# A change to a kernel

A Trainium2 kernel in raw Bass for eight cores. Each change is traced through the code before it is run; then its result is given, and at the end why.

## The inputs

From the reference program:

~~~python
kernel_name = 'mk_conv_seq_d1_conv_nhwc512_d753d5'
_drawn_inputs = setup_inputs
def setup_inputs(seed: int = 0):
    np.random.seed(seed)
    _w = jnp.asarray
    def _rec_inputs():
        import jax
        import jax.numpy as jnp
        _gk = jax.random.key(seed)
        x = -9.26e-05 + 0.9999 * jax.random.normal(jax.random.fold_in(_gk, 1), (8, 96, 96, 512), jnp.float32)
        return x
    x = _rec_inputs()
    def _L0_conv_setup():
        import jax, jax.numpy as jnp
        import numpy as np
        NEG_INF = -1e+30
        def _cc_attention(q, k, v):
            B, H, W, _ = q.shape
            sv = jnp.einsum('bhwc,bgwc->bhwg', q, k)
            eye = jnp.eye(H, dtype=bool)[:, None, :]
            sv = jnp.where(eye, NEG_INF, sv)
            sh = jnp.einsum('bhwc,bhuc->bhwu', q, k)
            a = jax.nn.softmax(jnp.concatenate([sv, sh], axis=-1), axis=-1)
            av, ah = (a[..., :H], a[..., H:H + W])
            yv = jnp.einsum('bhwg,bgwc->bhwc', av, v)
            yh = jnp.einsum('bhwu,bhuc->bhwc', ah, v)
            return yv + yh
        key = jax.random.key(seed)
        ks = jax.random.split(key, 7)
        B, H, W, C = (8, 96, 96, 512)
        c = C // 8
        s = lambda n: 1.0 / np.sqrt(n)
        return {'x': jax.random.normal(ks[0], (B, H, W, C), jnp.float32), 'Wq': jax.random.normal(ks[1], (C, c), jnp.float32) * s(C), 'bq': jnp.zeros((c,), jnp.float32), 'Wk': jax.random.normal(ks[2], (C, c), jnp.float32) * s(C), 'bk': jnp.zeros((c,), jnp.float32), 'Wv': jax.random.normal(ks[3], (C, C), jnp.float32) * s(C), 'bv': jnp.zeros((C,), jnp.float32), 'gamma': jnp.float32(0.5)}
    _L0_conv_all = _L0_conv_setup()
    _L0_conv_in = {k: v for k, v in _L0_conv_all.items() if k in ('Wq', 'bq', 'Wk', 'bk', 'Wv', 'bv', 'gamma', )}
    del _L0_conv_all
    return {
        "x": x,
        "L0_conv_Wq": _L0_conv_in["Wq"],
        "L0_conv_bq": _L0_conv_in["bq"],
        "L0_conv_Wk": _L0_conv_in["Wk"],
        "L0_conv_bk": _L0_conv_in["bk"],
        "L0_conv_Wv": _L0_conv_in["Wv"],
        "L0_conv_bv": _L0_conv_in["bv"],
        "L0_conv_gamma": _L0_conv_in["gamma"],
    }
def setup_inputs(seed=0):
    import zlib
    import numpy as np
    out = dict(_drawn_inputs(seed))
    spreads = {'L0_conv_bq': (0.0, 0.1), 'L0_conv_bk': (0.0, 0.1), 'L0_conv_bv': (0.0, 0.1)}
    factors = {}
    for name, (base, spread) in spreads.items():
        noise = np.random.default_rng([zlib.crc32(name.encode()), seed]).standard_normal(out[name].shape)
        drawn = base * np.exp(spread * noise) if base else spread * noise
        out[name] = jnp.asarray(drawn.astype(out[name].dtype))
    for name, factor in factors.items():
        out[name] = (out[name] * factor).astype(out[name].dtype)
    return out
~~~

## The kernel

This version passes the check below.

~~~python
import concourse.bass as bass
from concourse import mybir
from contextlib import ExitStack
FP32 = mybir.dt.float32
FP32R = mybir.dt.float32r
BF16 = mybir.dt.bfloat16
ALU = mybir.AluOpType
ACT = mybir.ActivationFunctionType
AX = mybir.AxisListType
NEG_INF = -1e30
P = 128
R = 4
S = 3
CHUNK = 2
DMA_SCRATCH = 1024
LOW_BASE, SBUF_BASE, SBUF_END = DMA_SCRATCH + 128, 16512, 229344
def pipeline(count, steps):
    leads = [lead for lead, _ in steps]
    for t in range(-max(leads), count - min(leads)):
        for lead, step in steps:
            if 0 <= t + lead < count:
                step(t + lead)
def within(step, first, end):
    return lambda i: step(i) if first <= i < end else None
class Place:
    def __init__(self, nc, offset, end):
        self.nc, self.offset, self.end = nc, offset, end
    def tensor(self, name, shape, dtype=FP32):
        size = 4
        for n in shape[1:]:
            size *= n
        t = self.nc.alloc_sbuf_tensor_at(name, shape, dtype, offset=self.offset)
        self.offset += (size + 31) // 32 * 32
        assert self.offset <= self.end, (name, self.offset, self.end)
        return t
def criss_cross_attention(nc, x, xt, w_kq_in, b_kq, w_v_in, b_v, gamma, out):
    H, W, C = x.shape
    GR, _, KC, TOK = xt.shape
    D = w_kq_in.shape[2] // 2
    assert H == W and 2 * D == P and C == KC * P and TOK == R * W and GR * R == H
    L = W
    GC = W // S
    chunks = [range(1)] + [range(i, min(i + CHUNK, GC)) for i in range(1, GC, CHUNK)]
    CH = len(chunks)
    chunk_of = {i: j for j, steps in enumerate(chunks) for i in steps}
    SC = S * CHUNK
    XC = 8
    XR = 2 * R
    XA, HL, QR, PC = 6, 4, 4, 3
    PADS = 6 + XC
    FIRST = 2
    BIAS = GR // 3
    LATE = GR - 5
    EARLY = GC - 6
    FIRST_W_V = GC - KC
    assert FIRST <= XA
    e_scratch = nc.dram_tensor("row_exps", (GR, W, R * L), FP32, kind="Internal").ap()
    kq_at = SBUF_BASE + 4 * KC * H * W
    free_at = kq_at + 4 * H * W
    mixed = Place(nc, SBUF_BASE, kq_at).tensor("mixed", [P, KC, W, H])
    kq = Place(nc, kq_at, free_at).tensor("kq", [P, H * W])
    keep = Place(nc, free_at, SBUF_END)
    ident = keep.tensor("ident", [P, P])
    factor = keep.tensor("factor", [H, W])
    factor_t = keep.tensor("factor_t", [W, H])
    bias_kq = keep.tensor("bias_kq", [P, 1])
    bias_out = keep.tensor("bias_out", [P, KC])
    gam = keep.tensor("gam", [P, 1])
    a = Place(nc, SBUF_BASE, kq_at)
    xa = [a.tensor(f"xa{i}", [P, KC, TOK]) for i in range(XA)]
    xa_hi = [a.tensor(f"xa_hi{i}", [P, KC, TOK], FP32R) for i in range(HL)]
    xa_lo = [a.tensor(f"xa_lo{i}", [P, KC, TOK], FP32R) for i in range(HL)]
    q_rows = [a.tensor(f"q_rows{i}", [D, TOK]) for i in range(QR)]
    e_rows = [a.tensor(f"e_rows{i}", [W, R, L]) for i in range(GR)]
    idle = a.tensor("idle", [P, 512], BF16)
    w_kq_raw = a.tensor("w_kq_raw", [P, KC, P])
    w_kq = [a.tensor(f"w_kq_{part}", [P, KC, P], FP32R) for part in ("hi", "lo")]
    low = Place(nc, LOW_BASE, SBUF_BASE)
    xc_low = [low.tensor(f"xc{i}", [P, C]) for i in range(2 * S, XC)]
    w_v_raw = low.tensor("w_v_raw", [P, KC, C])
    k_cols = [low.tensor(f"k_cols{i}", [P, S, H]) for i in range(2)]
    b = Place(nc, keep.offset, SBUF_END)
    xc = [b.tensor(f"xc{i}", [P, C]) for i in range(S)]
    q_cols = [b.tensor(f"q_cols{i}", [P, S, H]) for i in range(2)]
    xc += [b.tensor(f"xc{i}", [P, C]) for i in range(S, 2 * S)] + xc_low
    pt_cols = [b.tensor(f"pt_cols{i}", [P, S * H]) for i in range(2)]
    p_cols = [b.tensor(f"p_cols{i}", [H, SC, L]) for i in range(PC)]
    per_query = b.tensor("per_query", [H, 8, 2, SC])
    nmax_col, nmax, gap, sum_col, shrink, row_part, total, inv = (
        [per_query[:, i, j, :] for j in range(2)] for i in range(8))
    diag = b.tensor("diag", [L, L])
    nmax_row = b.tensor("nmax_row", [W, H])
    sum_row = b.tensor("sum_row", [W, H])
    nmax_row_t = b.tensor("nmax_row_t", [H, W])
    sum_row_t = b.tensor("sum_row_t", [H, W])
    c = Place(nc, kq_at, free_at)
    xr = [c.tensor(f"xr{i}", [W, C]) for i in range(R)]
    w_v = [c.tensor(f"w_v_{part}", [P, KC, C], FP32R) for part in ("hi", "lo")]
    e_in = [c.tensor(f"e_in{i}", [W, R, L]) for i in range(2)]
    pt_rows = [c.tensor(f"pt_rows{i}", [L, TOK]) for i in range(2)]
    mix_hi = [c.tensor("mix_hi0", [P, KC, TOK], FP32R)]
    c = Place(nc, keep.offset, SBUF_END)
    xr += [c.tensor(f"xr{i}", [W, C]) for i in range(R, XR)]
    assert XR - R == S + 1 and 4 * C <= 2 * 4 * S * H
    c.offset = keep.offset + S * 4 * C + 2 * 4 * S * H
    mix_hi.append(c.tensor("mix_hi1", [P, KC, TOK], FP32R))
    xo = [c.tensor(f"xo{i}", [P, KC, TOK]) for i in range(2)]
    low = Place(nc, LOW_BASE, SBUF_BASE)
    mix_sum = [low.tensor(f"mix_sum{i}", [P, KC, TOK]) for i in range(2)]
    mix_lo = [nc.alloc_sbuf_tensor_at(f"mix_lo{i}", [P, KC, TOK], FP32R, offset=LOW_BASE + 4 * i * KC * TOK)
              for i in range(2)]
    ctx = ExitStack()
    bank = [ctx.enter_context(nc.psum_tensor(f"bank{i}", [P, 512], FP32)) for i in range(8)]
    A_KQ, A_S, IDLE_A = (0, 1, 4), (2, 3, 7), 5
    B_Z, B_PT, B_S, B_NMAX, B_SUM, B_F = (0, 1, 2), 3, (4, 5), 6, 7, 7
    C_Z, C_PT, C_Y = (6, 0, 1, 7), 3, (4, 5, 2)
    def sem(name):
        return ctx.enter_context(nc.semaphore(name))
    def sems(name, n):
        return [sem(f"{name}{i}") for i in range(n)]
    w_kq_loaded = sem("w_kq_loaded")
    w_kq_hi_made = sem("w_kq_hi_made")
    w_kq_lo_made = sem("w_kq_lo_made")
    bias_kq_loaded = sem("bias_kq_loaded")
    w_v_loaded = sems("w_v_loaded", KC)
    bias_out_loaded = sem("bias_out_loaded")
    gam_loaded = sem("gam_loaded")
    bias_out_made = sem("bias_out_made")
    wv_hi_made = sem("wv_hi_made")
    wv_lo_made = sem("wv_lo_made")
    idle_made = sem("idle_made")
    zeroed = sem("zeroed")
    consts_made = sem("consts_made")
    padded = sem("padded")
    xa_first_loaded = sems("xa_first_loaded", FIRST * KC)
    xa_loaded = sems("xa_loaded", XA)
    hi_act_made = sem("hi_act_made")
    hi_dve_made = sem("hi_dve_made")
    lo_dve_made = sem("lo_dve_made")
    lo_pool_made = sem("lo_pool_made")
    kq_made = sem("kq_made")
    kq_kept = sem("kq_kept")
    q_rows_made = sem("q_rows_made")
    row_scores_made = sem("row_scores_made")
    row_max_made = sem("row_max_made")
    row_exps_made = sem("row_exps_made")
    row_exps_kept = sem("row_exps_kept")
    nmax_turned = sem("nmax_turned")
    nmax_t_made = sem("nmax_t_made")
    sum_turned = sem("sum_turned")
    sum_t_made = sem("sum_t_made")
    xc_loaded = sems("xc_loaded", XC)
    q_cols_made = sem("q_cols_made")
    k_cols_made = sem("k_cols_made")
    col_scores_made = sem("col_scores_made")
    col_scores_masked = sem("col_scores_masked")
    col_max_made = sem("col_max_made")
    joint_max_made = sem("joint_max_made")
    gap_made = sem("gap_made")
    col_exps_made = sem("col_exps_made")
    shrink_made = sem("shrink_made")
    row_part_made = sem("row_part_made")
    total_made = sem("total_made")
    inv_made = sem("inv_made")
    p_cols_made = sem("p_cols_made")
    factor_made = sem("factor_made")
    p_cols_turned = sem("p_cols_turned")
    pt_cols_made = sem("pt_cols_made")
    col_mixed = sems("col_mixed", S)
    col_kept = sems("col_kept", S)
    factor_turned = sem("factor_turned")
    factor_t_made = sem("factor_t_made")
    e_in_loaded = sems("e_in_loaded", 2)
    xr_loaded = sems("xr_loaded", XR)
    p_rows_made = sem("p_rows_made")
    p_rows_turned = sem("p_rows_turned")
    pt_rows_made = sem("pt_rows_made")
    row_mixed = sems("row_mixed", R)
    row_added = sem("row_added")
    mix_hi_made = sem("mix_hi_made")
    mix_lo_made = sem("mix_lo_made")
    projected = sem("projected")
    xo_loaded = sems("xo_loaded", 2)
    out_made = sem("out_made")
    stored = sems("stored", 2)
    HI_CUT, LO_CUT = 896, 1024
    HI_ACT, HI_DVE, LO_DVE, LO_POOL = slice(0, HI_CUT), slice(HI_CUT, KC * TOK), slice(0, LO_CUT), slice(LO_CUT, KC * TOK)
    def flat(tile):
        return tile[:, :, :].rearrange("c k t -> c (k t)")
    def pieces(g, share):
        return [slice(k * TOK, (k + 1) * TOK) for k in range(KC)] if g < FIRST else [share]
    def split_count(g, k, from_first):
        return KC * g + k + 1 if g < FIRST else (KC * FIRST if from_first else 0) + g - FIRST + 1
    def wait_xa(eng, g, k):
        if g < FIRST:
            eng.wait_ge(xa_first_loaded[KC * g + k], 16)
        else:
            eng.wait_ge(xa_loaded[g % XA], (g // XA + (g % XA >= FIRST)) * 16)
    def wait_hi(eng, g, k):
        if g < FIRST or k * TOK < HI_CUT:
            eng.wait_ge(hi_act_made, split_count(g, k, True))
        if g >= FIRST and (k + 1) * TOK > HI_CUT:
            eng.wait_ge(hi_dve_made, split_count(g, k, False))
    def wait_lo(eng, g, k):
        if g < FIRST or k * TOK < LO_CUT:
            eng.wait_ge(lo_dve_made, split_count(g, k, True))
        if g >= FIRST and (k + 1) * TOK > LO_CUT:
            eng.wait_ge(lo_pool_made, split_count(g, k, False))
    def chunk_cols(j):
        return slice(chunks[j].start * S, chunks[j].stop * S)
    def in_chunk(i, s):
        return (i - chunks[chunk_of[i]].start) * S + s
    def chunk_size(j):
        return len(chunks[j]) * S
    def mixed_col(i, s):
        return mixed[:, :, i * S + s, :]
    def mixed_bank(s):
        return bank[B_Z[s]][:, 0:KC * H].rearrange("c (k h) -> c k h", k=KC)
    block = ctx.enter_context(nc.Block())
    @block.sync
    def _(sp):
        sp.dma_start(w_kq_raw[:, :, :], w_kq_in).then_inc(w_kq_loaded, 16)
        for k in range(KC):
            sp.dma_start(xa[0][:, k, :], xt[0][:, k, :]).then_inc(xa_first_loaded[k], 16)
        sp.dma_start(bias_kq[:, :], b_kq).then_inc(bias_kq_loaded, 16)
        def load_xa(g):
            if g >= XA:
                for k in range(KC):
                    wait_lo(sp, g - XA, k)
            if 0 < g < FIRST:
                for k in range(KC):
                    sp.dma_start(xa[g][:, k, :], xt[g][:, k, :]).then_inc(xa_first_loaded[KC * g + k], 16)
            if g >= FIRST:
                sp.dma_start(xa[g % XA][:, :, :], xt[g]).then_inc(xa_loaded[g % XA], 16)
            if g == BIAS:
                sp.dma_start(gam[:, :], gamma.rearrange("(o n) -> o n", o=1).to_broadcast([P, 1])).then_inc(gam_loaded, 16)
                sp.dma_start(bias_out[:, :], b_v).then_inc(bias_out_loaded, 16)
        def wait_col_mixed(n):
            sp.wait_ge(col_mixed[n % S], n // S + 1)
        def load_xc(i, s):
            n = i * S + s
            if n >= XC:
                wait_col_mixed(n - XC)
            sp.dma_start(xc[n % XC][0:H, :], x[:, n, :]).then_inc(xc_loaded[n % XC], 16)
        def keep_exps(g):
            sp.wait_ge(row_exps_made, g + 1)
            sp.dma_start(e_scratch[g], e_rows[g][:, :, :].rearrange("w r l -> w (r l)")).then_inc(row_exps_kept, 16)
        def load_w_v(k):
            sp.dma_start(w_v_raw[:, k, :], w_v_in[:, k, :]).then_inc(w_v_loaded[k], 16)
        for g in range(GR):
            load_xa(g)
        for k in range(KC):
            load_w_v(k)
        for g in range(GR):
            if g >= GR - 2:
                for s in range(S):
                    load_xc(g - (GR - 2), s)
            keep_exps(g)
        def load_row(g, r):
            n = g * R + r
            if g >= 2:
                sp.wait_ge(row_mixed[r], g - 1)
            elif g == 1 and r < S:
                wait_col_mixed(W - XC + (r - W) % XC)
            sp.dma_start(xr[n % XR][:, :], x[n]).then_inc(xr_loaded[n % XR], 16)
        def load_exps(g):
            if g == 0:
                sp.wait_ge(row_exps_kept, GR * 16)
            if g >= 2:
                sp.wait_ge(p_rows_turned, g - 1)
            sp.dma_start(e_in[g % 2][:, :, :].rearrange("w r l -> w (r l)"), e_scratch[g]).then_inc(
                e_in_loaded[g % 2], 16)
        early = ([lambda: load_exps(0)] + [lambda r=r: load_row(0, r) for r in range(R)]
                 + [lambda: load_exps(1), lambda: load_row(1, S)])
        for i in range(2, GC):
            for s in range(S):
                load_xc(i, s)
            if i == EARLY:
                sp.wait_ge(col_scores_made, GC)
            if i >= EARLY:
                early[i - EARLY]()
        early[GC - EARLY]()
        def load_xo(g):
            if g == 0:
                sp.wait_ge(col_mixed[S - 1], GC)
                sp.wait_ge(factor_made, CH)
            if g >= 2:
                sp.wait_ge(stored[g % 2], (g // 2) * 16)
            sp.dma_start(xo[g % 2][:, :, :], xt[g]).then_inc(xo_loaded[g % 2], 16)
        def store_out(g):
            if g < GR - 1:
                sp.wait_ge(out_made, KC * (g + 1))
                sp.dma_start(out[g], xo[g % 2][:, :, :]).then_inc(stored[g % 2], 16)
            else:
                for k in range(KC):
                    sp.wait_ge(out_made, KC * g + k + 1)
                    sp.dma_start(out[g][:, k, :], xo[g % 2][:, k, :]).then_inc(stored[g % 2], 16)
        for r in range(S):
            load_row(1, r)
        def load_xr(g):
            if g >= 2:
                for r in range(R):
                    load_row(g, r)
        pipeline(GR, [(-1, store_out), (3, within(load_exps, 2, GR)), (3, load_xr), (1, load_xo)])
        sp.wait_ge(stored[0], GR // 2 * 16)
        sp.wait_ge(stored[1], (GR // 2 + KC - 1) * 16)
    @block.gpsimd
    def _(pool):
        nc.gpsimd.memset(idle[:, :], 0.0).then_inc(idle_made, 1)
        def split_low(g):
            wait_hi(pool, g, KC - 1)
            if g >= HL:
                pool.wait_ge(kq_made, g - HL + 1)
            nc.gpsimd.tensor_tensor(flat(xa_lo[g % HL])[:, LO_POOL], flat(xa[g % XA])[:, LO_POOL],
                                    flat(xa_hi[g % HL])[:, LO_POOL].bitcast(FP32), ALU.subtract).then_inc(lo_pool_made, 1)
        def make_constants():
            nc.gpsimd.memset(ident[:, :], 0.0)
            nc.gpsimd.memset(diag[:, :], 0.0).then_inc(zeroed, 1)
            pool.wait_ge(zeroed, 1)
            nc.gpsimd.affine_select(out=ident[:, :], in_=ident[:, :], compare_op=ALU.not_equal, fill=1.0, base=0,
                                    pattern=[[-1, P]], channel_multiplier=1)
            nc.gpsimd.affine_select(out=diag[:, :], in_=diag[:, :], compare_op=ALU.not_equal, fill=NEG_INF, base=0,
                                    pattern=[[-1, L]], channel_multiplier=1).then_inc(consts_made, 1)
        make_constants()
        pool.wait_ge(consts_made, 1)
        for i in range(2):
            nc.gpsimd.memset(q_cols[i][D:P, :, :], 0.0).then_inc(padded, 1)
            nc.gpsimd.memset(k_cols[i][D:P, :, :], 0.0).then_inc(padded, 1)
        pool.wait_ge(padded, 4)
        for i in range(2):
            nc.gpsimd.memset(pt_cols[i][L:P, :], 0.0).then_inc(padded, 1)
        for i in range(XC):
            nc.gpsimd.memset(xc[i][H:P, :], 0.0).then_inc(padded, 1)
        pool.wait_ge(padded, PADS)
        for g in range(FIRST, GR):
            split_low(g)
        pool.wait_ge(kq_kept, GR)
        for i in range(GC):
            if i >= 2:
                pool.wait_ge(col_scores_made, i - 1)
            nc.gpsimd.tensor_copy(q_cols[i % 2][0:D, :, :], kq[D:P, :].rearrange("d (h w) -> d w h", w=W)[
                :, i * S:(i + 1) * S, :]).then_inc(q_cols_made, 1)
            nc.gpsimd.tensor_copy(k_cols[i % 2][0:D, :, :], kq[0:D, :].rearrange("d (h w) -> d w h", w=W)[
                :, i * S:(i + 1) * S, :]).then_inc(k_cols_made, 1)
        def normalise_rows(g):
            pool.wait_ge(e_in_loaded[g % 2], (g // 2 + 1) * 16)
            if g == 0:
                pool.wait_ge(factor_t_made, 1)
            nc.gpsimd.tensor_tensor(e_in[g % 2][:, :, :], e_in[g % 2][:, :, :],
                                    factor_t[:, g * R:(g + 1) * R].unsqueeze(2).to_broadcast([W, R, L]),
                                    ALU.mult).then_inc(p_rows_made, 1)
        for g in range(GR):
            normalise_rows(g)
    @block.tensor
    def _(pe):
        def turn(dst, src, n):
            return nc.tensor.transpose(dst, src, ident[0:n, 0:n])
        def stay_warm(products, at):
            for _ in range(products):
                nc.tensor.matmul(bank[at][:, :], idle[:, 0:P], idle[:, :], start=True, stop=True)
        def project_kq(g):
            if g >= len(A_KQ):
                pe.wait_ge(kq_kept, g - len(A_KQ) + 1)
                pe.wait_ge(q_rows_made, g - len(A_KQ) + 1)
            kq_bank = bank[A_KQ[g % len(A_KQ)]][:, 0:TOK]
            for k in range(KC):
                wait_hi(pe, g, k)
                nc.tensor.matmul(kq_bank, w_kq[0][:, k, :], xa_hi[g % HL][:, k, :], start=k == 0, stop=False)
                if g == 0 and k == 0:
                    pe.wait_ge(w_kq_lo_made, 1)
                nc.tensor.matmul(kq_bank, w_kq[1][:, k, :], xa_hi[g % HL][:, k, :], start=False, stop=False)
                wait_lo(pe, g, k)
                last = nc.tensor.matmul(kq_bank, w_kq[0][:, k, :], xa_lo[g % HL][:, k, :], start=False, stop=k == KC - 1)
            last.then_inc(kq_made, 1)
        def score_rows(g):
            pe.wait_ge(kq_kept, g + 1)
            pe.wait_ge(q_rows_made, g + 1)
            if g >= len(A_S):
                pe.wait_ge(row_exps_made, g - len(A_S) + 1)
            for r in range(R):
                last = nc.tensor.matmul(bank[A_S[g % len(A_S)]][0:W, r * L:(r + 1) * L], q_rows[g % QR][:, r * W:(r + 1) * W],
                                        kq[0:D, g * TOK + r * W:g * TOK + (r + 1) * W], start=True, stop=True)
            last.then_inc(row_scores_made, 1)
        pe.wait_ge(idle_made, 1)
        stay_warm(9, IDLE_A)
        pe.wait_ge(w_kq_hi_made, 1)
        pipeline(GR, [(0, project_kq), (-2, score_rows)])
        def score_cols(i):
            if i == 0:
                pe.wait_ge(padded, PADS)
            pe.wait_ge(q_cols_made, i + 1)
            pe.wait_ge(k_cols_made, i + 1)
            if i >= 2:
                pe.wait_ge(col_scores_masked, i - 1)
            for s in range(S):
                last = nc.tensor.matmul(bank[B_S[i % 2]][0:H, s * L:(s + 1) * L], q_cols[i % 2][:, s, :],
                                        k_cols[i % 2][:, s, :], start=True, stop=True)
            last.then_inc(col_scores_made, 1)
        def turn_stats(i):
            if i == 0:
                pe.wait_ge(consts_made, 1)
                pe.wait_ge(row_max_made, GR)
                turn(bank[B_NMAX][0:H, 0:W], nmax_row[:, :], W).then_inc(nmax_turned, 1)
            if i == 2:
                pe.wait_ge(row_exps_made, GR)
                turn(bank[B_SUM][0:H, 0:W], sum_row[:, :], W).then_inc(sum_turned, 1)
        def turn_p_cols(i):
            pe.wait_ge(p_cols_made, chunk_of[i] + 1)
            if i >= 1:
                pe.wait_ge(pt_cols_made, i)
            for s in range(S):
                last = turn(bank[B_PT][0:L, s * H:(s + 1) * H], p_cols[chunk_of[i] % PC][:, in_chunk(i, s), :], H)
            last.then_inc(p_cols_turned, 1)
        def mix_cols(i):
            pe.wait_ge(pt_cols_made, i + 1)
            for s in range(S):
                n = i * S + s
                pe.wait_ge(xc_loaded[n % XC], (n // XC + 1) * 16)
                if i >= 1:
                    pe.wait_ge(col_kept[s], i)
                for k in range(KC):
                    last = nc.tensor.matmul(bank[B_Z[s]][:, k * H:(k + 1) * H], xc[n % XC][:, k * P:(k + 1) * P],
                                            pt_cols[i % 2][:, s * H:(s + 1) * H], start=True, stop=True)
                last.then_inc(col_mixed[s], 1)
        def turn_factor(i):
            if i == GC - 2:
                pe.wait_ge(factor_made, CH)
                pe.wait_ge(sum_t_made, 1)
                turn(bank[B_F][0:W, 0:H], factor[:, :], H).then_inc(factor_turned, 1)
        def turn_p_rows(g):
            pe.wait_ge(p_rows_made, g + 1)
            if g == 0:
                pe.wait_ge(pt_cols_made, GC)
            else:
                pe.wait_ge(pt_rows_made, g)
            for r in range(R):
                last = turn(bank[C_PT][0:L, r * W:(r + 1) * W], e_in[g % 2][:, r, :], W)
            last.then_inc(p_rows_turned, 1)
        def turn_first_rows(i):
            if i == GC - 1:
                turn_p_rows(0)
        BRIDGE_SCORES, BRIDGE_TURN = (0, 2, 2, 1, 2, 1), 3
        def bridge_scores(i):
            if i < len(BRIDGE_SCORES):
                stay_warm(BRIDGE_SCORES[i], B_Z[0])
        def bridge_turn(i):
            if i == 0:
                stay_warm(BRIDGE_TURN, B_Z[0])
        pipeline(GC, [(1, within(turn_p_cols, 2, GC)), (1, turn_factor), (0, turn_first_rows),
                      (0, mix_cols), (1, within(turn_p_cols, 1, 2)), (7, bridge_scores), (6, within(score_cols, 6, 7)),
                      (7, within(score_cols, 0, 6)), (7, within(score_cols, 7, GC)), (7, turn_stats), (3, bridge_turn),
                      (3, within(turn_p_cols, 0, 1))])
        def mix_rows(g):
            pe.wait_ge(pt_rows_made, g + 1)
            for r in range(R):
                if g == 0:
                    pe.wait_ge(*((nmax_t_made, 1), (col_kept[0], GC), (col_kept[1], GC), (factor_t_made, 1))[r])
                else:
                    pe.wait_ge(row_added, (g - 1) * R + r + 1)
                n = g * R + r
                pe.wait_ge(xr_loaded[n % XR], (n // XR + 1) * 16)
                for k in range(KC):
                    last = nc.tensor.matmul(bank[C_Z[r]][:, k * W:(k + 1) * W], xr[n % XR][:, k * P:(k + 1) * P],
                                            pt_rows[g % 2][:, r * W:(r + 1) * W], start=True, stop=True)
                last.then_inc(row_mixed[r], 1)
        def project_v(g):
            pe.wait_ge(mix_hi_made, g + 1)
            if g == 0:
                pe.wait_ge(wv_hi_made, KC)
                pe.wait_ge(wv_lo_made, KC)
            for m in range(KC):
                n = g * KC + m
                if n < len(C_Y):
                    pe.wait_ge(*((col_scores_masked, GC), (col_scores_masked, GC), (col_kept[2], GC))[n])
                else:
                    pe.wait_ge(out_made, n - len(C_Y) + 1)
                y = bank[C_Y[n % len(C_Y)]][:, 0:TOK]
                cols = slice(m * P, (m + 1) * P)
                for k in range(KC):
                    nc.tensor.matmul(y, w_v[0][:, k, cols], mix_hi[g % 2][:, k, :], start=k == 0, stop=False)
                    nc.tensor.matmul(y, w_v[1][:, k, cols], mix_hi[g % 2][:, k, :], start=False, stop=False)
                if m == 0:
                    pe.wait_ge(mix_lo_made, g + 1)
                for k in range(KC):
                    last = nc.tensor.matmul(y, w_v[0][:, k, cols], mix_lo[g % 2][:, k, :], start=False, stop=k == KC - 1)
                last.then_inc(projected, 1)
        pipeline(GR, [(2, within(turn_p_rows, 1, 2)), (1, mix_rows), (2, within(turn_p_rows, 2, GR)), (0, project_v)])
    @block.scalar
    def _(act):
        act.wait_ge(w_kq_loaded, 16)
        nc.scalar.copy(w_kq[0][:, :, :], w_kq_raw[:, :, :]).then_inc(w_kq_hi_made, 1)
        def split_high(g):
            if g >= HL:
                act.wait_ge(kq_made, g - HL + 1)
            for at in pieces(g, HI_ACT):
                wait_xa(act, g, at.start // TOK)
                nc.scalar.copy(flat(xa_hi[g % HL])[:, at], flat(xa[g % XA])[:, at]).then_inc(hi_act_made, 1)
        def keep_kq(g):
            if g == 0:
                act.wait_ge(bias_kq_loaded, 16)
            act.wait_ge(kq_made, g + 1)
            nc.scalar.activation(kq[:, g * TOK:(g + 1) * TOK], bank[A_KQ[g % len(A_KQ)]][:, 0:TOK], ACT.Identity,
                                 bias=bias_kq[:, :]).then_inc(kq_kept, 1)
        def exp_rows(g):
            act.wait_ge(row_max_made, g + 1)
            for r in range(R):
                row = g * R + r
                last = nc.scalar.activation(e_rows[g][:, r, :], bank[A_S[g % len(A_S)]][0:W, r * L:(r + 1) * L], ACT.Exp,
                                            bias=nmax_row[:, row:row + 1], accum_out=sum_row[:, row:row + 1])
            last.then_inc(row_exps_made, 1)
        pipeline(GR, [(0, within(keep_kq, 0, 1)), (2, split_high), (0, within(keep_kq, GR - 3, GR)), (-4, within(exp_rows, 0, LATE - 2)),
                      (-3, within(exp_rows, LATE - 2, LATE)),
                      (0, within(keep_kq, 1, GR - 3)), (-2, within(exp_rows, LATE, GR))])
        def keep_col(i, s):
            if i == 0 and s == 0:
                act.wait_ge(row_scores_made, GR)
                act.wait_ge(row_exps_kept, GR * 16)
            act.wait_ge(col_mixed[s], i + 1)
            nc.scalar.copy(mixed_col(i, s), mixed_bank(s)).then_inc(col_kept[s], 1)
        def exp_col(i, s):
            j, s = chunk_of[i], in_chunk(i, s)
            p = p_cols[j % PC]
            act.wait_ge(joint_max_made, j + 1)
            nc.scalar.activation(p[:, s, :], p[:, s, :], ACT.Exp, bias=nmax[j % 2][:, s:s + 1],
                                 accum_out=sum_col[j % 2][:, s:s + 1]).then_inc(col_exps_made, 1)
        def shrink_rows(i):
            j = chunk_of[i]
            if i == chunks[j].start:
                act.wait_ge(gap_made, j + 1)
                n = chunk_size(j)
                nc.scalar.activation(shrink[j % 2][:, 0:n], gap[j % 2][:, 0:n], ACT.Exp).then_inc(shrink_made, 1)
        def keep_pt_cols(i):
            act.wait_ge(p_cols_turned, i + 1)
            if i >= 2:
                act.wait_ge(col_mixed[S - 1], i - 1)
            nc.scalar.copy(pt_cols[i % 2][0:L, :], bank[B_PT][0:L, 0:S * H]).then_inc(pt_cols_made, 1)
        def make_w_v_high(i):
            k = i - FIRST_W_V
            if 0 <= k < KC:
                if k == 0:
                    act.wait_ge(gam_loaded, 16)
                act.wait_ge(w_v_loaded[k], 16)
                nc.scalar.activation(w_v[0][:, k, :], w_v_raw[:, k, :], ACT.Copy,
                                     scale=gam[:, :]).then_inc(wv_hi_made, 1)
        def keep_pt_rows(g):
            act.wait_ge(p_rows_turned, g + 1)
            if g >= 2:
                act.wait_ge(row_mixed[R - 1], g - 1)
            nc.scalar.copy(pt_rows[g % 2][:, :], bank[C_PT][0:L, 0:TOK]).then_inc(pt_rows_made, 1)
        def keep_first_pt_rows(i):
            if i == GC - 1:
                keep_pt_rows(0)
        pipeline(GC, [(1, within(keep_pt_cols, 1, GC)), (0, keep_first_pt_rows), (4, lambda i: exp_col(i, 0)),
                      (0, lambda i: keep_col(i, 0)), (4, lambda i: exp_col(i, 1)), (0, lambda i: keep_col(i, 1)),
                      (4, lambda i: exp_col(i, 2)), (4, shrink_rows),
                      (3, within(keep_pt_cols, 0, 1)), (0, make_w_v_high)])
        def split_mix_high(g):
            act.wait_ge(row_added, (g + 1) * R)
            if g >= 2:
                act.wait_ge(projected, (g - 1) * KC)
            nc.scalar.copy(mix_hi[g % 2][:, :, :], mix_sum[g % 2][:, :, :]).then_inc(mix_hi_made, 1)
        pipeline(GR, [(2, within(keep_pt_rows, 1, GR)), (1, split_mix_high)])
    @block.vector
    def _(dve):
        def split_high(g):
            if g >= HL:
                dve.wait_ge(kq_made, g - HL + 1)
            wait_xa(dve, g, KC - 1)
            nc.vector.tensor_copy(flat(xa_hi[g % HL])[:, HI_DVE], flat(xa[g % XA])[:, HI_DVE]).then_inc(hi_dve_made, 1)
        def split_low(g):
            for at in pieces(g, LO_DVE):
                wait_hi(dve, g, at.start // TOK)
                if g >= FIRST:
                    wait_hi(dve, g, (at.stop - 1) // TOK)
                nc.vector.tensor_tensor(flat(xa_lo[g % HL])[:, at], flat(xa[g % XA])[:, at],
                                        flat(xa_hi[g % HL])[:, at].bitcast(FP32), ALU.subtract).then_inc(lo_dve_made, 1)
        def scale_bias(g):
            if g == BIAS:
                dve.wait_ge(gam_loaded, 16)
                dve.wait_ge(bias_out_loaded, 16)
                nc.vector.tensor_scalar(bias_out[:, :], bias_out[:, :], gam[:, :], None, ALU.mult).then_inc(bias_out_made, 1)
        def max_rows(g):
            dve.wait_ge(row_scores_made, g + 1)
            nc.vector.tensor_reduce(nmax_row[:, g * R:(g + 1) * R],
                                    bank[A_S[g % len(A_S)]][0:W, 0:R * L].rearrange("w (r l) -> w r l", r=R),
                                    axis=AX.X, op=ALU.max, negate=True).then_inc(row_max_made, 1)
        dve.wait_ge(w_kq_hi_made, 1)
        nc.vector.tensor_tensor(w_kq[1][:, :, :], w_kq_raw[:, :, :], w_kq[0][:, :, :].bitcast(FP32),
                                ALU.subtract).then_inc(w_kq_lo_made, 1)
        def move_q_rows(g):
            if g == 0:
                dve.wait_ge(bias_kq_loaded, 16)
            dve.wait_ge(kq_kept, g + 1)
            if g >= QR:
                dve.wait_ge(row_scores_made, g - QR + 1)
            nc.vector.tensor_scalar(q_rows[g % QR][:, :], bank[A_KQ[g % len(A_KQ)]][D:P, 0:TOK], bias_kq[D:P, :], None,
                                    ALU.add).then_inc(q_rows_made, 1)
        pipeline(GR, [(2, within(split_high, FIRST, GR)), (2, split_low), (-3, within(max_rows, 0, LATE)), (-1, move_q_rows),
                      (-2, within(max_rows, LATE, GR)), (0, scale_bias)])
        def mask_cols(i):
            j = chunk_of[i]
            dve.wait_ge(col_scores_made, i + 1)
            if i == 0:
                dve.wait_ge(consts_made, 1)
            if j >= PC:
                dve.wait_ge(p_cols_turned, chunks[j - PC].stop)
            at = slice(in_chunk(i, 0), in_chunk(i, S))
            nc.vector.tensor_tensor(p_cols[j % PC][:, at, :],
                                    bank[B_S[i % 2]][0:H, 0:S * L].rearrange("h (s l) -> h s l", s=S),
                                    diag[:, :].unsqueeze(1).to_broadcast([H, S, L]), ALU.add).then_inc(col_scores_masked, 1)
        def max_cols(j):
            n = chunk_size(j)
            dve.wait_ge(col_scores_masked, chunks[j].stop)
            nc.vector.tensor_reduce(nmax_col[j % 2][:, 0:n], p_cols[j % PC][:, 0:n, :], axis=AX.X, op=ALU.max,
                                    negate=True).then_inc(col_max_made, 1)
        def turn_sums_back():
            dve.wait_ge(sum_turned, 1)
            nc.vector.tensor_copy(sum_row_t[:, :], bank[B_SUM][0:H, 0:W]).then_inc(sum_t_made, 1)
        def join_max(j):
            n = chunk_size(j)
            if j == 0:
                dve.wait_ge(nmax_turned, 1)
                nc.vector.tensor_copy(nmax_row_t[:, :], bank[B_NMAX][0:H, 0:W]).then_inc(nmax_t_made, 1)
                dve.wait_ge(nmax_t_made, 1)
            dve.wait_ge(col_max_made, j + 1)
            nc.vector.tensor_tensor(nmax[j % 2][:, 0:n], nmax_col[j % 2][:, 0:n], nmax_row_t[:, chunk_cols(j)],
                                    ALU.min).then_inc(joint_max_made, 1)
        def make_gap(j):
            n = chunk_size(j)
            dve.wait_ge(joint_max_made, j + 1)
            nc.vector.tensor_tensor(gap[j % 2][:, 0:n], nmax[j % 2][:, 0:n], nmax_row_t[:, chunk_cols(j)],
                                    ALU.subtract).then_inc(gap_made, 1)
        def scale_row_sums(j):
            n = chunk_size(j)
            if j == 0:
                dve.wait_ge(sum_t_made, 1)
            dve.wait_ge(shrink_made, j + 1)
            nc.vector.tensor_tensor(row_part[j % 2][:, 0:n], shrink[j % 2][:, 0:n], sum_row_t[:, chunk_cols(j)],
                                    ALU.mult).then_inc(row_part_made, 1)
        def add_sums(j):
            n = chunk_size(j)
            dve.wait_ge(row_part_made, j + 1)
            dve.wait_ge(col_exps_made, chunks[j].stop * S)
            nc.vector.tensor_tensor(total[j % 2][:, 0:n], row_part[j % 2][:, 0:n], sum_col[j % 2][:, 0:n], ALU.add).then_inc(total_made, 1)
        def invert_sums(j):
            n = chunk_size(j)
            dve.wait_ge(total_made, j + 1)
            nc.vector.reciprocal(inv[j % 2][:, 0:n], total[j % 2][:, 0:n]).then_inc(inv_made, 1)
        def normalise_cols(j):
            n = chunk_size(j)
            dve.wait_ge(inv_made, j + 1)
            nc.vector.tensor_tensor(p_cols[j % PC][:, 0:n, :], p_cols[j % PC][:, 0:n, :],
                                    inv[j % 2][:, 0:n].unsqueeze(2).to_broadcast([H, n, L]), ALU.mult).then_inc(p_cols_made, 1)
        def make_factor(j):
            n = chunk_size(j)
            nc.vector.tensor_tensor(factor[:, chunk_cols(j)], shrink[j % 2][:, 0:n], inv[j % 2][:, 0:n],
                                    ALU.mult).then_inc(factor_made, 1)
        def keep_last_col(i):
            dve.wait_ge(col_mixed[S - 1], i + 1)
            if i == 0:
                dve.wait_ge(col_kept[0], 1)
            nc.vector.tensor_copy(mixed_col(i, S - 1), mixed_bank(S - 1)).then_inc(col_kept[S - 1], 1)
        def sum_chunk(i):
            if i == chunks[chunk_of[i]].start:
                for step in (scale_row_sums, add_sums, invert_sums, normalise_cols, make_factor):
                    step(chunk_of[i])
        def max_chunk(i):
            if i == chunks[chunk_of[i]].stop - 1:
                for step in (max_cols, join_max, make_gap):
                    step(chunk_of[i])
        def first_chunks(i):
            turn_sums_back()
            for step, j in ((scale_row_sums, 0), (max_cols, 1), (add_sums, 0), (join_max, 1), (invert_sums, 0),
                            (make_gap, 1), (normalise_cols, 0), (make_factor, 0)):
                step(j)
        def turn_factor_back(i):
            if i == GC - 2:
                dve.wait_ge(factor_turned, 1)
                nc.vector.tensor_copy(factor_t[:, :], bank[B_F][0:W, 0:H]).then_inc(factor_t_made, 1)
        def make_w_v_low(i):
            k = i - FIRST_W_V
            if 0 <= k < KC:
                dve.wait_ge(wv_hi_made, k + 1)
                nc.vector.scalar_tensor_tensor(w_v[1][:, k, :], w_v_raw[:, k, :], gam[:, :],
                                               w_v[0][:, k, :].bitcast(FP32), ALU.mult, ALU.subtract).then_inc(
                    wv_lo_made, 1)
        pipeline(GC, [(0, turn_factor_back), (-1, keep_last_col), (3, within(sum_chunk, GC - 1, GC)),
                      (2, within(sum_chunk, 1, GC - 1)), (6, mask_cols),
                      (6, within(max_chunk, 0, 1)), (4, within(first_chunks, 0, 1)),
                      (6, within(max_chunk, chunks[2].start, GC)), (-1, make_w_v_low)])
        def add_rows(g):
            if g == 0:
                for s in range(S):
                    dve.wait_ge(col_kept[s], GC)
                dve.wait_ge(wv_lo_made, KC)
            if g >= 2:
                dve.wait_ge(projected, (g - 1) * KC)
            for r in range(R):
                dve.wait_ge(row_mixed[r], g + 1)
                nc.vector.tensor_tensor(mix_sum[g % 2][:, :, r * W:(r + 1) * W],
                                        bank[C_Z[r]][:, 0:KC * W].rearrange("c (k w) -> c k w", k=KC),
                                        mixed[:, :, :, g * R + r], ALU.add).then_inc(row_added, 1)
        def split_mix_low(g):
            dve.wait_ge(mix_hi_made, g + 1)
            nc.vector.tensor_tensor(mix_lo[g % 2][:, :, :], mix_sum[g % 2][:, :, :], mix_hi[g % 2][:, :, :].bitcast(FP32),
                                    ALU.subtract).then_inc(mix_lo_made, 1)
        def finish(g, m):
            if g == 0 and m == 0:
                dve.wait_ge(bias_out_made, 1)
            if m == 0:
                dve.wait_ge(xo_loaded[g % 2], (g // 2 + 1) * 16)
            n = g * KC + m
            dve.wait_ge(projected, n + 1)
            nc.vector.scalar_tensor_tensor(xo[g % 2][:, m, :], bank[C_Y[n % len(C_Y)]][:, 0:TOK], bias_out[:, m:m + 1],
                                           xo[g % 2][:, m, :], ALU.add, ALU.add).then_inc(out_made, 1)
        pipeline(GR, [(-1, lambda g: finish(g, KC - 1)), (1, add_rows), (0, lambda g: finish(g, 0)), (1, split_mix_low),
                      (0, lambda g: [finish(g, m) for m in range(1, KC - 1)])])
    ctx.close()
def kernel(x, L0_conv_Wq, L0_conv_bq, L0_conv_Wk, L0_conv_bk, L0_conv_Wv, L0_conv_bv, L0_conv_gamma):
    import numpy as np
    from concourse.bass_utils import run_bass_kernel_spmd
    x = np.asarray(x)
    cores, H, W, C = x.shape
    KC, GR, TOK = C // P, H // R, R * W
    def by_partition(w):
        return np.ascontiguousarray(np.asarray(w).reshape(KC, P, -1).transpose(1, 0, 2))
    shared = {
        "w_kq": by_partition(np.concatenate([np.asarray(L0_conv_Wk), np.asarray(L0_conv_Wq)], axis=1)),
        "b_kq": np.concatenate([np.asarray(L0_conv_bk), np.asarray(L0_conv_bq)]).reshape(P, 1),
        "w_v": by_partition(L0_conv_Wv),
        "b_v": np.ascontiguousarray(np.asarray(L0_conv_bv).reshape(KC, P).T),
        "gamma": np.asarray(L0_conv_gamma).reshape(1),
    }
    turned = x.reshape(cores, GR, TOK, KC, P).transpose(0, 1, 4, 3, 2)
    in_maps = [{"x": x[i], "xt": np.ascontiguousarray(turned[i]), **shared} for i in range(cores)]
    nc = bass.Bass("TRN2", target_bir_lowering=False, dynamic_dma_scratch_size=DMA_SCRATCH)
    args = [nc.dram_tensor(name, in_maps[0][name].shape, FP32, kind="ExternalInput").ap()
            for name in ("x", "xt", "w_kq", "b_kq", "w_v", "b_v", "gamma")]
    out = nc.dram_tensor("out", (GR, P, KC, TOK), FP32, kind="ExternalOutput").ap()
    criss_cross_attention(nc, *args, out)
    results = run_bass_kernel_spmd(nc, in_maps, core_ids=list(range(cores))).results
    outs = np.stack([results[i]["out"] for i in range(cores)])
    return np.ascontiguousarray(outs.transpose(0, 1, 4, 3, 2)).reshape(cores, H, W, C)
~~~

## The check

Each version is built for the chip and then run in the instruction-level simulator with its race detector on. The run must end, and the outputs must be finite and agree with the reference within bounds. A version can fail by a data race, a semaphore race, a deadlock, NaN or inf, wrong values, a read of memory that it has not written, or a refusal by the build. The simulator fills memory that was never written with NaN and refuses most reads of bytes that still belong to an earlier tile.

## Change 1, to the kernel above

~~~diff
--- before.py
+++ after.py
@@ -47,7 +47,7 @@
     XC = 8
     XR = 2 * R
     XA, HL, QR, PC = 6, 4, 4, 3
-    PADS = 6 + XC
+    PADS = 2 + XC
     FIRST = 2
     BIAS = GR // 3
     LATE = GR - 5
@@ -112,7 +112,9 @@
     ctx = ExitStack()
     bank = [ctx.enter_context(nc.psum_tensor(f"bank{i}", [P, 512], FP32)) for i in range(8)]
     A_KQ, A_S, IDLE_A = (0, 1, 4), (2, 3, 7), 5
-    B_Z, B_PT, B_S, B_NMAX, B_SUM, B_F = (0, 1, 2), 3, (4, 5), 6, 7, 7
+    B_Z, B_PT, B_S = (0, 1, 2), 3, (4, 5, 6, 7)
+    NMAX_AT, SUM_AT = slice(S * H, S * H + W), slice(S * H + W, S * H + 2 * W)
+    F_AT = slice(S * H, S * H + H)
     C_Z, C_PT, C_Y = (6, 0, 1, 7), 3, (4, 5, 2)
     def sem(name):
         return ctx.enter_context(nc.semaphore(name))
@@ -324,10 +326,6 @@
         make_constants()
         pool.wait_ge(consts_made, 1)
         for i in range(2):
-            nc.gpsimd.memset(q_cols[i][D:P, :, :], 0.0).then_inc(padded, 1)
-            nc.gpsimd.memset(k_cols[i][D:P, :, :], 0.0).then_inc(padded, 1)
-        pool.wait_ge(padded, 4)
-        for i in range(2):
             nc.gpsimd.memset(pt_cols[i][L:P, :], 0.0).then_inc(padded, 1)
         for i in range(XC):
             nc.gpsimd.memset(xc[i][H:P, :], 0.0).then_inc(padded, 1)
@@ -335,13 +333,17 @@
         for g in range(FIRST, GR):
             split_low(g)
         pool.wait_ge(kq_kept, GR)
-        for i in range(GC):
-            if i >= 2:
-                pool.wait_ge(col_scores_made, i - 1)
-            nc.gpsimd.tensor_copy(q_cols[i % 2][0:D, :, :], kq[D:P, :].rearrange("d (h w) -> d w h", w=W)[
-                :, i * S:(i + 1) * S, :]).then_inc(q_cols_made, 1)
-            nc.gpsimd.tensor_copy(k_cols[i % 2][0:D, :, :], kq[0:D, :].rearrange("d (h w) -> d w h", w=W)[
-                :, i * S:(i + 1) * S, :]).then_inc(k_cols_made, 1)
+        kq_by_col = kq[:, :].rearrange("d (h w) -> d w h", w=W)
+        def gather_cols(u):
+            if u >= 2:
+                pool.wait_ge(col_scores_made, 2 * (u - 1))
+            for part in range(2):
+                cols = slice((2 * u + part) * S, (2 * u + part + 1) * S)
+                half = slice(part * D, (part + 1) * D)
+                nc.gpsimd.tensor_copy(q_cols[u % 2][half, :, :], kq_by_col[D:P, cols, :]).then_inc(q_cols_made, 1)
+                nc.gpsimd.tensor_copy(k_cols[u % 2][half, :, :], kq_by_col[0:D, cols, :]).then_inc(k_cols_made, 1)
+        for u in range(GC // 2):
+            gather_cols(u)
         def normalise_rows(g):
             pool.wait_ge(e_in_loaded[g % 2], (g // 2 + 1) * 16)
             if g == 0:
@@ -385,25 +387,35 @@
         stay_warm(9, IDLE_A)
         pe.wait_ge(w_kq_hi_made, 1)
         pipeline(GR, [(0, project_kq), (-2, score_rows)])
-        def score_cols(i):
-            if i == 0:
-                pe.wait_ge(padded, PADS)
+        def score_col(i, s):
+            u, half = i // 2, slice((i % 2) * D, (i % 2 + 1) * D)
+            last = nc.tensor.matmul(bank[B_S[i % 4]][0:H, s * L:(s + 1) * L], q_cols[u % 2][half, s, :],
+                                    k_cols[u % 2][half, s, :], start=True, stop=True)
+            if s == S - 1:
+                last.then_inc(col_scores_made, 1)
+        def score_first_cols(i):
             pe.wait_ge(q_cols_made, i + 1)
             pe.wait_ge(k_cols_made, i + 1)
-            if i >= 2:
-                pe.wait_ge(col_scores_masked, i - 1)
             for s in range(S):
-                last = nc.tensor.matmul(bank[B_S[i % 2]][0:H, s * L:(s + 1) * L], q_cols[i % 2][:, s, :],
-                                        k_cols[i % 2][:, s, :], start=True, stop=True)
-            last.then_inc(col_scores_made, 1)
+                score_col(i, s)
+        def score_two_cols(i):
+            if i % 2:
+                return
+            pe.wait_ge(q_cols_made, i + 2)
+            pe.wait_ge(k_cols_made, i + 2)
+            if i >= 4:
+                pe.wait_ge(col_scores_masked, i - 2)
+            for s in range(S):
+                score_col(i, s)
+                score_col(i + 1, s)
         def turn_stats(i):
             if i == 0:
                 pe.wait_ge(consts_made, 1)
                 pe.wait_ge(row_max_made, GR)
-                turn(bank[B_NMAX][0:H, 0:W], nmax_row[:, :], W).then_inc(nmax_turned, 1)
+                turn(bank[B_PT][0:H, NMAX_AT], nmax_row[:, :], W).then_inc(nmax_turned, 1)
             if i == 2:
                 pe.wait_ge(row_exps_made, GR)
-                turn(bank[B_SUM][0:H, 0:W], sum_row[:, :], W).then_inc(sum_turned, 1)
+                turn(bank[B_PT][0:H, SUM_AT], sum_row[:, :], W).then_inc(sum_turned, 1)
         def turn_p_cols(i):
             pe.wait_ge(p_cols_made, chunk_of[i] + 1)
             if i >= 1:
@@ -412,6 +424,8 @@
                 last = turn(bank[B_PT][0:L, s * H:(s + 1) * H], p_cols[chunk_of[i] % PC][:, in_chunk(i, s), :], H)
             last.then_inc(p_cols_turned, 1)
         def mix_cols(i):
+            if i == 0:
+                pe.wait_ge(padded, PADS)
             pe.wait_ge(pt_cols_made, i + 1)
             for s in range(S):
                 n = i * S + s
@@ -426,7 +440,7 @@
             if i == GC - 2:
                 pe.wait_ge(factor_made, CH)
                 pe.wait_ge(sum_t_made, 1)
-                turn(bank[B_F][0:W, 0:H], factor[:, :], H).then_inc(factor_turned, 1)
+                turn(bank[B_PT][0:W, F_AT], factor[:, :], H).then_inc(factor_turned, 1)
         def turn_p_rows(g):
             pe.wait_ge(p_rows_made, g + 1)
             if g == 0:
@@ -447,14 +461,15 @@
             if i == 0:
                 stay_warm(BRIDGE_TURN, B_Z[0])
         pipeline(GC, [(1, within(turn_p_cols, 2, GC)), (1, turn_factor), (0, turn_first_rows),
-                      (0, mix_cols), (1, within(turn_p_cols, 1, 2)), (7, bridge_scores), (6, within(score_cols, 6, 7)),
-                      (7, within(score_cols, 0, 6)), (7, within(score_cols, 7, GC)), (7, turn_stats), (3, bridge_turn),
+                      (0, mix_cols), (1, within(turn_p_cols, 1, 2)), (7, bridge_scores), (7, within(score_first_cols, 0, 2)),
+                      (7, within(score_two_cols, 2, 6)), (6, within(score_two_cols, 6, 8)), (7, within(score_two_cols, 8, GC)),
+                      (7, turn_stats), (3, bridge_turn),
                       (3, within(turn_p_cols, 0, 1))])
         def mix_rows(g):
             pe.wait_ge(pt_rows_made, g + 1)
             for r in range(R):
                 if g == 0:
-                    pe.wait_ge(*((nmax_t_made, 1), (col_kept[0], GC), (col_kept[1], GC), (factor_t_made, 1))[r])
+                    pe.wait_ge(*((col_scores_masked, GC), (col_kept[0], GC), (col_kept[1], GC), (col_scores_masked, GC))[r])
                 else:
                     pe.wait_ge(row_added, (g - 1) * R + r + 1)
                 n = g * R + r
@@ -606,7 +621,7 @@
                 dve.wait_ge(p_cols_turned, chunks[j - PC].stop)
             at = slice(in_chunk(i, 0), in_chunk(i, S))
             nc.vector.tensor_tensor(p_cols[j % PC][:, at, :],
-                                    bank[B_S[i % 2]][0:H, 0:S * L].rearrange("h (s l) -> h s l", s=S),
+                                    bank[B_S[i % 4]][0:H, 0:S * L].rearrange("h (s l) -> h s l", s=S),
                                     diag[:, :].unsqueeze(1).to_broadcast([H, S, L]), ALU.add).then_inc(col_scores_masked, 1)
         def max_cols(j):
             n = chunk_size(j)
@@ -615,12 +630,12 @@
                                     negate=True).then_inc(col_max_made, 1)
         def turn_sums_back():
             dve.wait_ge(sum_turned, 1)
-            nc.vector.tensor_copy(sum_row_t[:, :], bank[B_SUM][0:H, 0:W]).then_inc(sum_t_made, 1)
+            nc.vector.tensor_copy(sum_row_t[:, :], bank[B_PT][0:H, SUM_AT]).then_inc(sum_t_made, 1)
         def join_max(j):
             n = chunk_size(j)
             if j == 0:
                 dve.wait_ge(nmax_turned, 1)
-                nc.vector.tensor_copy(nmax_row_t[:, :], bank[B_NMAX][0:H, 0:W]).then_inc(nmax_t_made, 1)
+                nc.vector.tensor_copy(nmax_row_t[:, :], bank[B_PT][0:H, NMAX_AT]).then_inc(nmax_t_made, 1)
                 dve.wait_ge(nmax_t_made, 1)
             dve.wait_ge(col_max_made, j + 1)
             nc.vector.tensor_tensor(nmax[j % 2][:, 0:n], nmax_col[j % 2][:, 0:n], nmax_row_t[:, chunk_cols(j)],
@@ -676,7 +691,7 @@
         def turn_factor_back(i):
             if i == GC - 2:
                 dve.wait_ge(factor_turned, 1)
-                nc.vector.tensor_copy(factor_t[:, :], bank[B_F][0:W, 0:H]).then_inc(factor_t_made, 1)
+                nc.vector.tensor_copy(factor_t[:, :], bank[B_PT][0:W, F_AT]).then_inc(factor_t_made, 1)
         def make_w_v_low(i):
             k = i - FIRST_W_V
             if 0 <= k < KC:
~~~

### Trace

1. The diff, hunk by hunk:
- `PADS` goes from 6+XC to 2+XC = 10 (semaphore `padded`).
- `B_S` becomes banks 4, 5, 6, 7. `B_NMAX`, `B_SUM` and `B_F` vanish, and `NMAX_AT` = 288:384, `SUM_AT` = 384:480, `F_AT` = 288:384 are columns of bank 3.
- Pool: four memsets and `pool.wait_ge(padded, 4)` are removed. `gather_cols(u)` fills partitions 0:64 and 64:128 of `q_cols`/`k_cols` with two column groups.
- PE: `score_col`, `score_first_cols` and `score_two_cols` use K=64 and bank `B_S[i % 4]`.
- PE: the `turn_stats` and `turn_factor` targets move to bank 3. The `padded` wait moves to `mix_cols(0)`, and the pipeline order changes.
- `mix_rows(0)`: r=0 and r=3 now wait for `col_scores_masked` GC.
- DVE: `mask_cols` reads `i % 4`. The nmax, sum and factor copies read bank 3.

2. Constants: H=W=96, GR=24, GC=32, D=64. Chunks are [0], [1,2], …, [29,30], [31], so CH=17.

3. `padded`: two `pt_cols` memsets plus eight `xc` memsets make 10, which equals PADS. The PE's first read of those pads is in `mix_cols(0)`, behind `pe.wait_ge(padded, PADS)`. The earlier K=128 scores that needed padding are gone, because each matmul reads exactly the written half. This closes.

4. Gather counts. u=0 raises `q_cols_made` and `k_cols_made` to 2, and u=1 to 4. u=2 overwrites buffer 0 after `col_scores_made` >= 2, which means columns 0 and 1 are scored. u=15 waits for 28, meaning groups 26 and 27, the previous users of buffer 1, are done. `score_first_cols(i)` waits i+1 and the pair form waits i+2. Source and destination both have 64 partitions, starting at 0 or 64, and the copies are in SBUF, legal for the Pool engine. Both matmul operands share a half, so the row position agrees. This closes.

5. Row tiles: do two different row tiles hit one bank? `score_col(i, s)` uses rows 0:64 and bank `B_S[i % 4]`, while i+1 uses rows 64:128 and the next bank. The pairs are 4/5 and 6/7, so an even bank always gets the lower half and an odd bank the upper half. No shared bank arises among them.

6. Reuse inside the column phase: pair i rewrites the banks of i-4 and i-3, whose masks are complete at i-2. The code waits `col_scores_masked` >= i-2 for i >= 4. For i=4 that is 2, for i=30 it is 28. This closes. Progress: PE pair 4 at t=-3 needs `mask_cols(1)`, DVE t=-5. Pair 6 at t=0 needs masks through 3, pair 8 at t=1 needs masks through 5, and `mask_cols(5)` at t=-1 needs one turned group, issued by PE at t=-3. No cycle appears.

7. First use of each score bank: who used it before, in the row phase? `A_KQ` = (0, 1, 4), `A_S` = (2, 3, 7), `IDLE_A` = 5.
- Bank 4: last projection g=23 (23 % 3 = 2). Pool begins gathering after `kq_kept` GR, but DVE's `move_q_rows(23)` also reads the bank. `score_rows(23)` on PE waits `q_rows_made` 24 before the column phase, so that closes.
- Bank 5 holds only PE products. Bank 6 is unused.
- Bank 7: row scores g=2, 5, …, 23, since 23 % 3 = 2. Readers are `max_rows(23)` on DVE and `exp_rows(23)` on ACT.

8. The first write to bank 7 in the column phase is column group 3, inside `score_two_cols(2)` at lead 7, t=-5. The PE order from the end of the row phase is:
- `score_rows(23)`, having waited `row_exps_made` >= 21.
- t=-7: `score_first_cols(0)`, then `turn_stats(0)`, which waits `row_max_made` GR.
- t=-6: `stay_warm(2, bank 0)`, then `score_first_cols(1)`.
- t=-5: `stay_warm(2, bank 0)`, then `score_two_cols(2)`, then `turn_stats(2)`.

`score_two_cols(2)` waits `q_cols_made` 4 and `k_cols_made` 4, and no masked wait because i < 4. The wait that covers the exponentials, `pe.wait_ge(row_exps_made, GR)`, is in `turn_stats(2)`, listed after the scores in the same tick.

9. Does something carry `row_exps_made` 24 indirectly? `q_cols_made` 4 comes from Pool, whose last foreign wait is `kq_kept` GR, ACT's `keep_kq(23)` at t=23. ACT runs `exp_rows(23)` at lead -2, t=25, after that increment. Thus Pool's gather does not follow it. `row_max_made` GR orders only DVE's reduction, and `exp_rows(23)` itself waits for that. The largest exponent count PE holds is 21. Nothing orders ACT's four reads of `bank[7][0:W, r * L:(r + 1) * L]`, columns 0:384, against PE's writes of columns 0:288, rows 0:96. The bytes are the same. The old code scored into banks 4 and 5 and touched bank 7 only after the wait. This is an unordered write-after-read.

10. Is it reachable in time? After `keep_kq(23)`, ACT still has several groups of four activations, while Pool needs eight copies. The spans are comparable, and the semaphores guarantee nothing either way. If PE wins, the exponentials come from column scores as well.

11. Bank 3 at its first use: its last row scores are g=22. `turn_stats(0)` writes columns 288:384 after `row_max_made` 24 only. `exp_rows(22)` reads `bank[3]` columns 0:384, and PE holds `row_exps_made` 21, meaning groups 0 to 20. Group 22 is not covered. So the nmax transpose, at t=-7, overwrites the r=3 scores of group 22 (columns 288:384) with no order against ACT. ACT runs `exp_rows(22)` at t=24, and `row_max_made` 24 may come before or during it. This is a second race of overlapping bytes, met even earlier than the one in step 9. The old target was bank 6, which had no reader.

12. Bank 3 later. `turn_stats(2)` writes `SUM_AT` without `nmax_t_made`, so it can meet DVE's nmax read in the same bank. `turn_factor(30)` follows `turn_p_cols(30)` directly, while ACT's `keep_pt_cols(30)` needs only `p_cols_turned` 31 and `col_mixed[S - 1]` 29 to read bank 3; `factor_made` 17 comes from DVE at t=28 and may already stand. `turn_p_cols(31)` waits only `p_cols_made` 17 and `pt_cols_made` 31, so it can overlap DVE's `factor_t` copy. The Trainium skill (PSUM page) states that two engines on one bank and quadrant collide whichever columns they touch. These are additional unordered bank accesses.

13. `mix_rows(0)`: banks 6 and 7 were read last by `mask_cols(30)` and `mask_cols(31)`, covered by `col_scores_masked` 32. Bank 3's factor read is not awaited by r=3 any more. `turn_p_rows(0)` waits `p_rows_made` 1, which follows Pool's `factor_t_made` wait, so it closes. The factor read ends first.

14. Weighing: deadlock, build refusal and unwritten reads find no support. The missing orders in steps 9 and 11 exist on every schedule, and both involve same-byte PE writes against ACT reads. The one in step 11 is met first: `turn_stats(0)` into bank 3 against `exp_rows(22)`. The forecast is a data race reported around the hand-over from row to column phase.

Verdict before the run: it fails with a data race (chance of passing: 4 in 100).

### Result

The version failed with a data race.

~~~text
PsumBankConflict: PSUM bank conflict (core 0): PE WRITE(bank3) and the earlier Activation READ(bank3) both use PSUM bank 3, partitions 0-31, and nothing orders them: the earlier instruction is Activation instruction #147 and engine PE is only synchronized with Activation instructions through #139.
Prior Instruction I-5021 : ACT Activation out=[dt.float32@e_rows22_91_set+288:[[384, 96], [1, 96]], dt.float32@sum_row_118_set+91:[[96, 96], [1, 1]]] in=[dt.float32@bank3_set+288:[[512, 96], [1, 96]], dt.float32@nmax_row_117_set+91:[[96, 96], [1, 1]], 1, 0] func=ActivationFunctionType.Exp  update:S[row_exps_made]++1
Current Instruction I-1811 :  PE Matmult out=[dt.float32@bank3_set+288:[[512, 96], [1, 96]]] in=[dt.float32@ident_45_set:[[128, 96], [1, 96]], dt.float32@nmax_row_117_set:[[96, 96], [1, 96]]] start_tensor_calc=True stop_tensor_calc=True is_transpose=True tile_size=(128, 128) tile_position=(0, 0)  update:S[nmax_turned]++1
~~~

## Trying a fix

Step 11 found this: PE I-1811 is `turn_stats(0)`, Activation #147 is `exp_rows(22)`, r=3. `row_exps_made` GR there closes it and step 9's bank 7. Step 12's bank 3 overlaps need `nmax_t_made`, `pt_cols_made` GC-1 and `factor_t_made` before the next PE write.

~~~diff
--- before.py
+++ after.py
@@ -413,10 +413,13 @@
                 pe.wait_ge(consts_made, 1)
                 pe.wait_ge(row_max_made, GR)
+                pe.wait_ge(row_exps_made, GR)
                 turn(bank[B_PT][0:H, NMAX_AT], nmax_row[:, :], W).then_inc(nmax_turned, 1)
             if i == 2:
-                pe.wait_ge(row_exps_made, GR)
+                pe.wait_ge(nmax_t_made, 1)
                 turn(bank[B_PT][0:H, SUM_AT], sum_row[:, :], W).then_inc(sum_turned, 1)
         def turn_p_cols(i):
             pe.wait_ge(p_cols_made, chunk_of[i] + 1)
+            if i == GC - 1:
+                pe.wait_ge(factor_t_made, 1)
             if i >= 1:
                 pe.wait_ge(pt_cols_made, i)
@@ -441,4 +444,5 @@
                 pe.wait_ge(factor_made, CH)
                 pe.wait_ge(sum_t_made, 1)
+                pe.wait_ge(pt_cols_made, GC - 1)
                 turn(bank[B_PT][0:W, F_AT], factor[:, :], H).then_inc(factor_turned, 1)
         def turn_p_rows(g):
~~~

Every foreign bank 3 access now finishes before the next PE write. The risk is a cycle. `exp_rows(23)` needs only row work; the nmax copy needs group 0; `keep_pt_cols(30)` needs mixing through 28; the factor copy needs `factor_turned`, mixing through 28 and the first `w_v` split. None needs a later PE step. What remains is an unseen fault in the 64-row matmuls or their banks, so a pass is likely. Chance of passing: 88 in 100.

The patched version passed the check.

The run confirms that the added waits order every access the detector saw and do not deadlock; it was not run on a chip. It tests no wait alone. The patch cures the fault and keeps every hunk's aim. It gives up the overlap of `exp_rows(23)` with the nmax transpose and column group 1: GR - 1 would do in `turn_stats(0)`, with GR before `score_two_cols(2)`. The factor steps in bank 3 are serialised too.

## Why change 1 failed

The rule is from the Trainium skill's PSUM page: different engines touching one bank and quadrant must be ordered. In the passing kernel the nmax transpose went to bank 6, unused in the row phase, and the column phase touched bank 7 only after `pe.wait_ge(row_exps_made, GR)`. A chip would be harmed if the accesses overlap: the page gives a `PSUM_COLLISION` and wrong reads, and a write landing first replaces the scores.

The trace in hindsight. Step 11 decided it, and the result confirms its place as first met. Steps 9 and 12 named further faults that no run shows separately: bank 7 against `exp_rows(23)`, the sum transpose against the nmax copy, and the factor transpose and copy against their bank 3 neighbours. The patched version keeps all the banks and orders each of these by a wait. Step 10's timing estimate was a guess and the verdict did not need it.

To carry over. When a change moves a PSUM target to another bank at a phase boundary, find that bank's last reader on every engine in the earlier phase, and compare its increment with the highest count the writing engine has actually waited for.
